# Start of the MLP phase pulled into the attention tail, with piece transposes and their copies issued in pairs over four SBUF buffers

A Trainium2 kernel in raw Bass, reviewed for correctness before it was run.

## The reference

~~~python
import numpy as np
import jax
import jax.numpy as jnp
def _softmax(x, axis=-1):
    return jax.nn.softmax(x, axis=axis)
def _gelu(x):
    return jax.nn.gelu(x, approximate=True)
def _silu(x):
    return jax.nn.silu(x)
def _sigmoid(x):
    return jax.nn.sigmoid(x)
def _layernorm(x, axis=-1, eps=1e-05):
    m = jnp.mean(x, axis=axis, keepdims=True)
    v = jnp.var(x, axis=axis, keepdims=True)
    return (x - m) / jnp.sqrt(v + eps)
def _scatter_add(tgt, idx, src, axis=0):
    return tgt.at[idx].add(src)
def _segment_sum(src, seg, n):
    return jax.ops.segment_sum(src, seg, n)
kernel_name = 'mk_conv_seq_d1_conv_nhwc128_r2_d59a15'
def setup_inputs(seed: int=0):
    np.random.seed(seed)
    _w = jnp.asarray
    def _rec_inputs():
        import jax
        import jax.numpy as jnp
        _gk = jax.random.key(seed)
        x = -0.000125 + 0.9999 * jax.random.normal(jax.random.fold_in(_gk, 1), (32, 32, 32, 64), jnp.float32)
        return x
    x = _rec_inputs()
    def _L0_conv_setup():
        import jax, jax.numpy as jnp
        import numpy as np
        W_DIM = 8
        SHIFT = 4
        HEADS = 4
        def _rel_pos_index(w):
            coords = np.stack(np.meshgrid(np.arange(w), np.arange(w), indexing='ij'))
            flat = coords.reshape(2, -1)
            rel = flat[:, :, None] - flat[:, None, :]
            rel = rel.transpose(1, 2, 0) + (w - 1)
            return rel[..., 0] * (2 * w - 1) + rel[..., 1]
        def _shift_mask(H, W, w, s):
            img = np.zeros((H, W), dtype=np.int32)
            cnt = 0
            for hs in (slice(0, -w), slice(-w, -s), slice(-s, None)):
                for ws in (slice(0, -w), slice(-w, -s), slice(-s, None)):
                    img[hs, ws] = cnt
                    cnt += 1
            win = img.reshape(H // w, w, W // w, w).transpose(0, 2, 1, 3).reshape(-1, w * w)
            diff = win[:, None, :] - win[:, :, None]
            return np.where(diff != 0, -1000000000.0, 0.0).astype(np.float32)
        def _ln(x, g, b):
            mu = x.mean(-1, keepdims=True)
            var = x.var(-1, keepdims=True)
            return (x - mu) / jnp.sqrt(var + 1e-05) * g + b
        def _window_partition(x, w):
            B, H, W, C = x.shape
            x = x.reshape(B, H // w, w, W // w, w, C).transpose(0, 1, 3, 2, 4, 5)
            return x.reshape(-1, w * w, C)
        def _window_reverse(win, w, B, H, W):
            C = win.shape[-1]
            x = win.reshape(B, H // w, W // w, w, w, C).transpose(0, 1, 3, 2, 4, 5)
            return x.reshape(B, H, W, C)
        key = jax.random.key(seed)
        ks = jax.random.split(key, 6)
        B, H, W, C = (32, 32, 32, 64)
        d_ff = 4 * C
        return {'x': jax.random.normal(ks[0], (B, H, W, C), jnp.float32), 'ln1_g': jnp.ones((C,), jnp.float32), 'ln1_b': jnp.zeros((C,), jnp.float32), 'qkv_w': jax.random.normal(ks[1], (C, 3 * C), jnp.float32) * 0.02, 'qkv_b': jnp.zeros((3 * C,), jnp.float32), 'proj_w': jax.random.normal(ks[2], (C, C), jnp.float32) * 0.02, 'proj_b': jnp.zeros((C,), jnp.float32), 'rpb': jax.random.normal(ks[3], ((2 * W_DIM - 1) ** 2, HEADS), jnp.float32) * 0.02, 'ln2_g': jnp.ones((C,), jnp.float32), 'ln2_b': jnp.zeros((C,), jnp.float32), 'fc1_w': jax.random.normal(ks[4], (C, d_ff), jnp.float32) * 0.02, 'fc1_b': jnp.zeros((d_ff,), jnp.float32), 'fc2_w': jax.random.normal(ks[5], (d_ff, C), jnp.float32) * 0.02, 'fc2_b': jnp.zeros((C,), jnp.float32)}
    _L0_conv_all = _L0_conv_setup()
    _L0_conv_in = {k: v for k, v in _L0_conv_all.items() if k in ('ln1_g', 'ln1_b', 'qkv_w', 'qkv_b', 'proj_w', 'proj_b', 'rpb', 'ln2_g', 'ln2_b', 'fc1_w', 'fc1_b', 'fc2_w', 'fc2_b')}
    del _L0_conv_all
    return {'x': x, 'L0_conv_ln1_g': _L0_conv_in['ln1_g'], 'L0_conv_ln1_b': _L0_conv_in['ln1_b'], 'L0_conv_qkv_w': _L0_conv_in['qkv_w'], 'L0_conv_qkv_b': _L0_conv_in['qkv_b'], 'L0_conv_proj_w': _L0_conv_in['proj_w'], 'L0_conv_proj_b': _L0_conv_in['proj_b'], 'L0_conv_rpb': _L0_conv_in['rpb'], 'L0_conv_ln2_g': _L0_conv_in['ln2_g'], 'L0_conv_ln2_b': _L0_conv_in['ln2_b'], 'L0_conv_fc1_w': _L0_conv_in['fc1_w'], 'L0_conv_fc1_b': _L0_conv_in['fc1_b'], 'L0_conv_fc2_w': _L0_conv_in['fc2_w'], 'L0_conv_fc2_b': _L0_conv_in['fc2_b']}
def reference(x, L0_conv_ln1_g, L0_conv_ln1_b, L0_conv_qkv_w, L0_conv_qkv_b, L0_conv_proj_w, L0_conv_proj_b, L0_conv_rpb, L0_conv_ln2_g, L0_conv_ln2_b, L0_conv_fc1_w, L0_conv_fc1_b, L0_conv_fc2_w, L0_conv_fc2_b):
    import jax
    import jax.numpy as jnp
    def _L0_conv_ref(x, ln1_g, ln1_b, qkv_w, qkv_b, proj_w, proj_b, rpb, ln2_g, ln2_b, fc1_w, fc1_b, fc2_w, fc2_b):
        import jax, jax.numpy as jnp
        import numpy as np
        W_DIM = 8
        SHIFT = 4
        HEADS = 4
        def _rel_pos_index(w):
            coords = np.stack(np.meshgrid(np.arange(w), np.arange(w), indexing='ij'))
            flat = coords.reshape(2, -1)
            rel = flat[:, :, None] - flat[:, None, :]
            rel = rel.transpose(1, 2, 0) + (w - 1)
            return rel[..., 0] * (2 * w - 1) + rel[..., 1]
        def _shift_mask(H, W, w, s):
            img = np.zeros((H, W), dtype=np.int32)
            cnt = 0
            for hs in (slice(0, -w), slice(-w, -s), slice(-s, None)):
                for ws in (slice(0, -w), slice(-w, -s), slice(-s, None)):
                    img[hs, ws] = cnt
                    cnt += 1
            win = img.reshape(H // w, w, W // w, w).transpose(0, 2, 1, 3).reshape(-1, w * w)
            diff = win[:, None, :] - win[:, :, None]
            return np.where(diff != 0, -1000000000.0, 0.0).astype(np.float32)
        def _ln(x, g, b):
            mu = x.mean(-1, keepdims=True)
            var = x.var(-1, keepdims=True)
            return (x - mu) / jnp.sqrt(var + 1e-05) * g + b
        def _window_partition(x, w):
            B, H, W, C = x.shape
            x = x.reshape(B, H // w, w, W // w, w, C).transpose(0, 1, 3, 2, 4, 5)
            return x.reshape(-1, w * w, C)
        def _window_reverse(win, w, B, H, W):
            C = win.shape[-1]
            x = win.reshape(B, H // w, W // w, w, w, C).transpose(0, 1, 3, 2, 4, 5)
            return x.reshape(B, H, W, C)
        B, H, W, C = x.shape
        w, s, nh = (W_DIM, SHIFT, HEADS)
        hd = C // nh
        N = w * w
        nW = H // w * (W // w)
        h = _ln(x, ln1_g, ln1_b)
        h = jnp.roll(h, (-s, -s), axis=(1, 2))
        win = _window_partition(h, w)
        qkv = win @ qkv_w + qkv_b
        q, k, v = jnp.split(qkv, 3, axis=-1)
        nB = win.shape[0]
        q = q.reshape(nB, N, nh, hd)
        k = k.reshape(nB, N, nh, hd)
        v = v.reshape(nB, N, nh, hd)
        attn = jnp.einsum('bnhd,bmhd->bhnm', q, k) * hd ** (-0.5)
        bias = rpb[jnp.asarray(_rel_pos_index(w))]
        attn = attn + bias.transpose(2, 0, 1)[None]
        mask = jnp.asarray(_shift_mask(H, W, w, s))
        attn = attn.reshape(B, nW, nh, N, N) + mask[None, :, None]
        attn = jax.nn.softmax(attn.reshape(nB, nh, N, N), axis=-1)
        out = jnp.einsum('bhnm,bmhd->bnhd', attn, v).reshape(nB, N, C)
        out = out @ proj_w + proj_b
        out = _window_reverse(out, w, B, H, W)
        out = jnp.roll(out, (s, s), axis=(1, 2))
        x = x + out
        h2 = _ln(x, ln2_g, ln2_b)
        h2 = jax.nn.gelu(h2 @ fc1_w + fc1_b) @ fc2_w + fc2_b
        return x + h2
    def _gn(v, G=32, eps=1e-05):
        B_, H_, W_, C_ = v.shape
        g = v.reshape(B_, H_, W_, G, C_ // G)
        m = jnp.mean(g, axis=(1, 2, 4), keepdims=True)
        s = jnp.var(g, axis=(1, 2, 4), keepdims=True)
        return ((g - m) / jnp.sqrt(s + eps)).reshape(v.shape)
    def _ln_c(v, eps=1e-06):
        m = jnp.mean(v, axis=-1, keepdims=True)
        s = jnp.var(v, axis=-1, keepdims=True)
        return (v - m) / jnp.sqrt(s + eps)
    def _ln_t(v, eps=1e-05):
        m = jnp.mean(v, axis=-1, keepdims=True)
        s = jnp.var(v, axis=-1, keepdims=True)
        return (v - m) / jnp.sqrt(s + eps)
    def _to_tokens(v):
        B_, H_, W_, C_ = v.shape
        return v.reshape(B_, H_ * W_, C_)
    def _from_tokens(t, like):
        return t.reshape(like.shape)
    x = _L0_conv_ref(x, L0_conv_ln1_g, L0_conv_ln1_b, L0_conv_qkv_w, L0_conv_qkv_b, L0_conv_proj_w, L0_conv_proj_b, L0_conv_rpb, L0_conv_ln2_g, L0_conv_ln2_b, L0_conv_fc1_w, L0_conv_fc1_b, L0_conv_fc2_w, L0_conv_fc2_b)
    return x
_drawn_inputs = setup_inputs
def setup_inputs(seed=0):
    import zlib
    import numpy as np
    out = dict(_drawn_inputs(seed))
    spreads = {'L0_conv_ln1_g': (1.0, 0.6),
     'L0_conv_ln1_b': (0.0, 0.8),
     'L0_conv_qkv_b': (0.0, 0.499),
     'L0_conv_proj_b': (0.0, 0.1),
     'L0_conv_ln2_g': (1.0, 0.6),
     'L0_conv_ln2_b': (0.0, 2.0),
     'L0_conv_fc1_b': (0.0, 0.482),
     'L0_conv_fc2_b': (0.0, 0.1)}
    factors = {'L0_conv_qkv_w': 8.0, 'L0_conv_proj_w': 3.509, 'L0_conv_rpb': 8.0}
    for name, (base, spread) in spreads.items():
        noise = np.random.default_rng([zlib.crc32(name.encode()), seed]).standard_normal(out[name].shape)
        drawn = base * np.exp(spread * noise) if base else spread * noise
        out[name] = jnp.asarray(drawn.astype(out[name].dtype))
    for name, factor in factors.items():
        out[name] = (out[name] * factor).astype(out[name].dtype)
    return out
~~~

## The kernel before

This version passed the check below.

Parts that the change does not touch are left out, as marked.

~~~python
from contextlib import ExitStack
import numpy as np
import concourse.bass as bass
from concourse import mybir
F32 = mybir.dt.float32
ACT = mybir.ActivationFunctionType
ALU = mybir.AluOpType
AXX = mybir.AxisListType.X
P = 128
BATCH, SIDE, C = 32, 32, 64
WIN, SHIFT, HEADS = 8, 4, 4
HD = C // HEADS
N = WIN * WIN
FF = 4 * C
GI = P // SIDE
GROUPS = BATCH // GI
ROW = SIDE * C
PIECE = WIN * C
PIECES = ROW // PIECE
STEPS = 2 * GI
PAIRS = STEPS * GROUPS
BANK = 512
IMG = 4 * P
S = GROUPS * PIECES
EPS = 1e-5
NEG = -1e9
VW = 2 * (HD + 1)
BY_COLUMN = np.arange(N).reshape(WIN, WIN).T.reshape(-1)
# ... lines 29 to 33 left out
def shift_masks():
    region = np.zeros((SIDE, SIDE), np.int32)
    parts = (slice(0, -WIN), slice(-WIN, -SHIFT), slice(-SHIFT, None))
    for a, hs in enumerate(parts):
        for b, ws in enumerate(parts):
# ... lines 39 to 47 left out
TR, PV, OUT = 1, 2, 3
TAIL = OUT + 1
# ... lines 50 to 56 left out
def all_tasks():
    found = [(-1, "XT", 0, 0), (-1, "XT", 0, 1), (-1, "QK", 0, 0), (-1, "V", 0, 0), (-1, "QK", 0, 1)]
    for g in range(GROUPS):
        for s, kind, i in group_tasks(g == 0, g == GROUPS - 1):
            of = g + 1 if kind == "XT" or i >= GI else g - 1 if kind == "Y" else g
            found.append((STEPS * g + s, kind, of, i % GI))
    return found + [(PAIRS + OUT + 0.5, "Y", GROUPS - 1, w) for w in range(2)]
TASKS = all_tasks()
BEFORE = {task[1:]: before[1:] for before, task in zip(TASKS, TASKS[1:])}
COUNT = {task[1:]: sum(other[1] == task[1] for other in TASKS[:t + 1]) for t, task in enumerate(TASKS)}
def tasks_at(n):
    return [task[1:] for task in TASKS if task[0] == n]
LN_STEPS = {"sum": (-4, -4, -3, -2), "mean": (-4, None, -3, -2), "centre": (-4, -4, -3, -2),
            "square": (-2, -1, 0, 1), "square_sum": (-1, 0, 1, 2), "rstd": (-1, 0, 1, 2),
            "scale": (0, 1, 2, 3)}
LN_STEPS_FIRST = {"sum": (-1,) * 4, "mean": (-1, None, -1, -1), "centre": (-1,) * 4,
                  "square": (-1,) * 4, "square_sum": (0,) * 4, "rstd": (0, 0, 1, 1),
                  "scale": (1, 1, 2, 2)}
def ln_at(stage, n):
    found = []
    for group in range(1, GROUPS + 1):
        steps = LN_STEPS_FIRST if group == 1 else LN_STEPS
        found += [(group, i) for i, at in enumerate(steps[stage])
                  if at is not None and STEPS * (group - 1) + at == n]
    return found
PARAM_COLUMNS = [("wqkv", 3 * P), ("gain", 2), ("shift", 2), ("bqkv", 3), ("turn", 2), ("bf1", 2), ("bproj", C),
                 ("bf2", C), ("rpb", HEADS * N), ("mask", 2 * P), ("proj", C), ("w1", 2 * P),
                 ("w2", 2 * C)]
def build(nc, x_d, params_d, out_d):
    with ExitStack() as ctx:
        def sb(name, *shape, dtype=F32):
            return ctx.enter_context(nc.sbuf_tensor(name, [P, *shape], dtype))
        def sem(name):
            return ctx.enter_context(nc.semaphore(name))
        def psum(name, banks):
            return ctx.enter_context(nc.psum_tensor(name, [P, banks * BANK], F32))
# ... lines 93 to 95 left out
        work2 = psum("work", 2)
        work = [work2[:, 0:BANK], work2[:, BANK:2 * BANK]]
        outs, outsT = outs2[:, 0:BANK], outs2[:, BANK:2 * BANK]
        x = sb("x", GROUPS * ROW)
        xn = sb("xn", ROW)
        xT = [sb(f"xT{i}", GI * IMG) for i in range(2)]
        qT = [sb(f"qT{i}", IMG) for i in range(2)]
        kT = [sb(f"kT{i}", IMG) for i in range(2)]
        kX = [sb(f"kX{i}", 2, IMG) for i in range(2)]
        vX = [sb(f"vX{i}", 32, VW) for i in range(2)]
        probs = [sb(f"probs{i}", 2 * BANK) for i in range(4)]
        probsT = [sb(f"probsT{i}", 2 * BANK) for i in range(2)]
        o_rows = [sb(f"o_rows{i}", 2 * P) for i in range(2)]
        oT = [sb(f"oT{i}", GI * IMG) for i in range(2)]
        negmax = [sb(f"negmax{i}", 16) for i in range(4)]
        inverse = [sb(f"inverse{i}", 16) for i in range(2)]
        squares = [sb(f"squares{i}", PIECE) for i in range(PIECES)]
        stat_sum = sb("stat_sum", SIDE)
        stat_mean = sb("stat_mean", SIDE)
        stat_sq = sb("stat_sq", SIDE)
        stat_var = sb("stat_var", SIDE)
        stat_rstd = sb("stat_rstd", SIDE)
        minus_half = sb("minus_half", SIDE)
        one_over_c = sb("one_over_c", SIDE)
        eps = sb("eps", SIDE)
        ident = sb("ident", P)
        v_bias = sb("v_bias", P)
        y_bias = sb("y_bias", C)
        bias = sb("bias", 3, BANK)
        params = sb("params", sum(width for _, width in PARAM_COLUMNS))
        def param(name):
            at = 0
            for other, width in PARAM_COLUMNS:
                if other == name:
                    return params[:, at:at + width]
                at += width
        wraw = param("wqkv").rearrange("q (t o) -> q t o", t=3)
        w1raw = param("w1")
        w2 = param("w2").rearrange("q (t o) -> q t o", t=2)
        rpb, mask = param("rpb"), param("mask")
        gain, shift, bqkv_raw, bf1_raw = (param(k) for k in ("gain", "shift", "bqkv", "bf1"))
        turn = param("turn")
        bproj, bf2, proj = param("bproj"), param("bf2"), param("proj")
        wqkv = sb("wqkv", 3, P)
        w1 = sb("w1", FF)
        bqkv = sb("bqkv", 2)
        bf1 = sb("bf1", 2)
        xT2 = [sb(f"xT2_{i}", BANK) for i in range(2)]
        hidden = [[probs[2 * i + half] for half in range(2)] for i in range(2)]
        xT2_bank = [scores[:, 0:BANK], scores[:, BANK:2 * BANK]]
        fc1_bank = [trans, outs2]
        x_loaded, params_in = [sem(f"x_loaded{i}") for i in range(2)], sem("params_in")
        pool_ready, zeroed, vX_zeroed = sem("pool_ready"), sem("zeroed"), sem("vX_zeroed")
        params_ready, bias_made = sem("params_ready"), sem("bias_made")
        y_bias_summed, y_bias_made = sem("y_bias_summed"), sem("y_bias_made")
        y_biased, bf2_added = sem("y_biased"), sem("bf2_added")
        w1_ready, biases_summed = sem("w1_ready"), sem("biases_summed")
        scores_ready, scores_taken = sem("scores_ready"), sem("scores_taken")
        negmax_ready, shifted, probs_ready = sem("negmax_ready"), sem("shifted"), sem("probs_ready")
        trans_ready, trans_copied = sem("trans_ready"), sem("trans_copied")
        outs_ready, inverse_ready, outs_taken = sem("outs_ready"), sem("inverse_ready"), sem("outs_taken")
        oT_ready, oT_copied = sem("oT_ready"), sem("oT_copied")
        work_ready = {kind: sem(f"{kind}_ready") for kind in ("XT", "QK", "V", "Y")}
        xT_copied, k_copied, q_copied = sem("xT_copied"), sem("k_copied"), sem("q_copied")
        first_keys = sem("first_keys")
        v_copied, y_added = sem("v_copied"), sem("y_added")
        work_taken = {"XT": xT_copied, "QK": q_copied, "V": v_copied, "Y": y_added}
        kX_loaded = [sem(f"kX_loaded{i}") for i in range(2)]
        ln_sum, ln_mean, ln_centred = sem("ln_sum"), sem("ln_mean"), sem("ln_centred")
        ln_squares, ln_sq, ln_var = sem("ln_squares"), sem("ln_sq"), sem("ln_var")
        ln_rstd, xn_ready = sem("ln_rstd"), sem("xn_ready")
        xT2_ready, xT2_copied = sem("xT2_ready"), sem("xT2_copied")
        fc1_ready, gelu_done = sem("fc1_ready"), sem("gelu_done")
        y2_ready, out_ready, stored = sem("y2_ready"), sem("out_ready"), sem("stored")
        xn_v = xn[:, :].rearrange("q (p c w f) -> q p c w f", p=2, c=WIN, w=2)
        def first_half(G, i):
            before = (i - 1) % PIECES
            return (xn_v[:, before // 2, SHIFT:WIN, before % 2, :],
                    x[:, G * ROW + i * PIECE:][:, 0:SHIFT * C], i * WIN, SHIFT)
        def second_half(G, i):
            return (xn_v[:, i // 2, 0:SHIFT, i % 2, :],
                    x[:, G * ROW + i * PIECE + SHIFT * C:][:, 0:SHIFT * C], i * WIN + SHIFT, SHIFT)
        def halves(G, i):
            found = [first_half(G, i)] if i else []
            found.append(second_half(G, i))
            return found + ([first_half(G, 0)] if i == PIECES - 1 else [])
        CENTRED = (2, 3, 4, 4)
        COPIES = 2 * GI
        KX_DMAS = 4
# ... lines 185 to 188 left out
        MEANS = 1 + 3 * (GROUPS - 1)
        block = ctx.enter_context(nc.Block())
        def rows_of(hbm, g, c0=0, c1=SIDE):
            for a in range(GI):
                for r0, r1, s0 in ((0, SIDE - SHIFT, SHIFT), (SIDE - SHIFT, SIDE, 0)):
                    rows = hbm[g * GI + a:g * GI + a + 1, s0:s0 + r1 - r0, c0:c1]
                    yield (x[SIDE * a + r0:SIDE * a + r1, g * ROW + c0 * C:g * ROW + c1 * C],
                           rows.rearrange("o r c f -> (o r) (c f)"))
        @block.sync
        def _(sp):
# ... lines 199 to 214 left out
            sp.wait_ge(zeroed, 2)
            for n in range(-1, PAIRS):
                g, s = divmod(n, STEPS)
                for kind, of, i in tasks_at(n) + tasks_at(n + 0.5):
                    if kind == "QK" and (of, i) != (0, 0):
                        spread_keys(of, i)
                if n in (1, STEPS - 2):
                    load(2 if n == 1 else 3)
                if g > 0 and s == 2 and g + 3 < GROUPS:
                    load(g + 3)
            stores = 0
            for g in range(GROUPS):
                last = g == GROUPS - 1
                for i in range(PIECES):
                    if i < PIECES - 1 and not last:
# ... lines 230 to 237 left out
        def _(pool):
# ... lines 239 to 253 left out
            def rstd(u, j, pieces=1):
                cols = slice(j * WIN, (j + pieces) * WIN)
                pool.wait_ge(ln_sq, u + 1)
                nc.gpsimd.tensor_tensor(stat_var[:, cols], stat_sq[:, cols], eps[:, cols], ALU.add)\
# ... lines 258 to 269 left out
            def centre2(s):
                r = s % PIECES
                mean(S + s + 1, MEANS + s + 1, slice(r * WIN, (r + 1) * WIN))
                if s >= PIECES:
                    pool.wait_ge(xT2_ready, s - 3)
                centre(xn[:, r * PIECE:(r + 1) * PIECE].rearrange("q (a f) -> q a f", f=C),
                       x[:, s * PIECE:(s + 1) * PIECE], r * WIN, WIN).then_inc(ln_centred, 1)
            mean(PIECES, 1, slice(0, SIDE))
            centre(*first_half(0, 0))
            centre(*second_half(0, 0)).then_inc(ln_centred, 1)
# ... lines 280 to 287 left out
            def norm(n):
                for group, i in ln_at("scale", n):
                    scale(PIECES * group + i, i)
                for group, i in ln_at("mean", n):
                    if group < GROUPS:
                        a, b = ((0, 2), None, (2, 3), (3, 4))[i]
                        mean(PIECES * group + b, means_before(group, i), slice(a * WIN, b * WIN))
                for group, i in ln_at("centre", n):
                    if group == GROUPS:
                        if i == 0:
                            pool.wait_ge(work_ready["XT"], COUNT["XT", GROUPS - 1, 1])
                        centre2(i)
                        continue
# ... lines 301 to 307 left out
            norm(-1)
            for n in range(PAIRS):
                shift_pair(n)
                norm(n)
# ... lines 312 to 317 left out
        def _(dve):
# ... lines 319 to 322 left out
            def square_sum(u, r):
                dve.wait_ge(ln_squares, u + 1)
                nc.vector.tensor_reduce(stat_sq[:, r * WIN:(r + 1) * WIN],
                                        squares[r % PIECES][:, :].rearrange("q (a f) -> q a f", f=C),
                                        AXX, ALU.add).then_inc(ln_sq, 1)
            def scale_rows(u, j):
                dve.wait_ge(ln_rstd, u + 1)
                chunk = xn[:, j * PIECE:(j + 1) * PIECE].rearrange("q (a f) -> q a f", f=C)
# ... lines 331 to 363 left out
            for j in range(PIECES):
                scale_rows(j, j)
                if j >= 2:
                    continue
# ... lines 368 to 397 left out
            def norm(n):
                for group, i in ln_at("square_sum", n):
                    square_sum(PIECES * group + i, i)
                for group, i in ln_at("sum", n):
                    if group == GROUPS:
                        sum2(i)
                        continue
# ... lines 405 to 416 left out
            def add_y(of, w):
                dve.wait_ge(work_ready["Y"], COUNT["Y", of, w])
                dve.wait_ge(y_biased, 2 * (of + 1))
                rows = x[:, of * ROW:(of + 1) * ROW]
                if w == 0:
                    dst = rows.rearrange("q (p c) -> q p c", p=2)[:, :, SHIFT * C:SHIFT * C + PIECE]
                    src = work2[:, :].rearrange("q (p c) -> q p c", p=2)
                    nc.vector.tensor_tensor(dst, src, dst, ALU.add).then_inc(y_added, 1)
                    return
                for bank, c0, col, n in ((0, 0, WIN + SHIFT, WIN), (1, 0, SIDE - SHIFT, SHIFT),
                                         (1, SHIFT, 0, SHIFT)):
                    dst = rows[:, col * C:(col + n) * C]
                    done = nc.vector.tensor_tensor(dst, work[bank][:, c0 * C:(c0 + n) * C], dst,
                                                   ALU.add)
                done.then_inc(y_added, 1)
            nc.vector.tensor_scalar(w1[:, :], w1raw[:, :], gain[:, 1:2], None, ALU.mult)\
              .then_inc(w1_ready, 1)
            dve.wait_ge(y_bias_made, 1)
            norm(-1)
            dve.wait_ge(params_ready, 5)
            dve.wait_ge(work_ready["QK"], 1)
            for odd in range(2):
                nc.vector.tensor_scalar(kX[0][:, odd, :], work[1], bqkv[:, 1:2], turn[:, odd:odd + 1],
                                        ALU.add, ALU.mult).then_inc(first_keys, 1)
            for n in range(PAIRS + TAIL):
                if n < PAIRS:
                    bias_and_max(n)
                if 0 <= n - OUT < PAIRS:
                    divide(n - OUT)
                for kind, of, i in tasks_at(n - 0.5):
                    if kind == "Y":
                        add_y(of, i)
                norm(n)
                if n < PAIRS and n % STEPS in (3, 5):
                    add_y_bias(n // STEPS, (n % STEPS - 3) // 2)
            for kind, of, i in tasks_at(PAIRS + TAIL - 0.5):
                add_y(of, i)
            dve.wait_ge(y_added, COUNT["Y", GROUPS - 1, 1])
            for s in range(S + 2):
                if s >= 2:
                    dve.wait_ge(y2_ready, s - 1)
                    dve.wait_ge(bf2_added, s - 1)
                    dst = x[:, (s - 2) * PIECE:(s - 1) * PIECE]
                    nc.vector.tensor_tensor(dst, work[s % 2], dst, ALU.add).then_inc(out_ready, 1)
                if s + 4 < S:
                    sum2(s + 4)
                if PIECES <= s + 2 < S:
                    scale_rows(S + s + 2, (s + 2) % PIECES)
                if PIECES <= s + 3 < S:
                    square_sum(S + s + 3, (s + 3) % PIECES)
                if s < S:
                    dve.wait_ge(ln_centred, S + s + 1)
                    dst = x[:, s * PIECE:(s + 1) * PIECE].rearrange("q (a f) -> q a f", f=C)
                    nc.vector.tensor_tensor(dst, dst, bf2[:, :].unsqueeze(1).to_broadcast([P, WIN, C]),
                                            ALU.add).then_inc(bf2_added, 1)
        @block.scalar
        def _(act):
            def square(u, j, centred):
                act.wait_ge(ln_centred, centred)
                if u >= PIECES:
                    act.wait_ge(ln_sq, u - PIECES + 1)
                nc.scalar.activation(squares[j % PIECES][:, :], xn[:, j * PIECE:(j + 1) * PIECE], ACT.Square,
                                     scale=float(C) ** -0.5).then_inc(ln_squares, 1)
            def take(kind, of, i):
                par = i % 2
                act.wait_ge(work_ready[kind], COUNT[kind, of, i])
                if kind == "XT":
                    dst = xT[of % 2][:, :].rearrange("q (i p c r) -> q p c i r", p=2, r=WIN, c=WIN)
                    nc.scalar.activation(dst[:, i],
                                         work2[:, :].rearrange("q (c i r) -> q c i r", c=WIN, r=WIN),
                                         ACT.Copy).then_inc(xT_copied, 1)
                elif kind == "QK":
                    if (of, i) != (0, 0):
                        nc.scalar.activation(kT[par][:, :], work[1], ACT.Identity, bias=bqkv[:, 1:2])\
                          .then_inc(k_copied, 1)
                    nc.scalar.activation(qT[par][:, :], work[0], ACT.Identity, bias=bqkv[:, 0:1],
                                         scale=float(HD) ** -0.5).then_inc(q_copied, 1)
                elif kind == "V":
                    for p in range(2):
                        half = slice(N * p, N * (p + 1))
                        src = work2[half, :].rearrange("q (w a) -> q w a", w=2)[:, :, 0:4 * C]
                        dst = vX[par][half, :, (HD + 1) * p:(HD + 1) * p + HD]
                        done = nc.scalar.activation(
                            dst.rearrange("q (w a) d -> q w a d", w=2),
                            src.rearrange("q w (a d) -> q w a d", d=HD), ACT.Copy)
                    done.then_inc(v_copied, 1)
            for j in range(PIECES):
                square(j, j, PIECES)
            act.wait_ge(biases_summed, 1)
            nc.scalar.activation(bqkv[:, 1:2], scores[:, 1:2], ACT.Copy).then_inc(params_ready, 1)
            nc.scalar.activation(v_bias[:, :], scores[:, 2:3].to_broadcast([P, P]), ACT.Copy)\
              .then_inc(params_ready, 1)
            nc.scalar.activation(bqkv[:, 0:1], scores[:, 0:1], ACT.Copy, scale=float(HD) ** -0.5)\
              .then_inc(params_ready, 1)
            nc.scalar.activation(bf1[:, :], scores[:, 3:5], ACT.Copy).then_inc(params_ready, 1)
            act.wait_ge(zeroed, 2)
            def squares_of(n):
                for group, j in ln_at("square", n):
                    u = PIECES * group + j
                    square(u, j, u + 1 if group == GROUPS else PIECES * group + CENTRED[j])
            for kind, of, i in tasks_at(-1):
                take(kind, of, i)
            squares_of(-1)
            def exp(n):
                act.wait_ge(shifted, n + 1)
                nc.scalar.activation(probs[n % 4][:, :], probs[n % 4][:, :], ACT.Exp)\
                  .then_inc(probs_ready, 1)
            def copy_trans(n):
                act.wait_ge(trans_ready, n + 1)
                nc.scalar.activation(probsT[n % 2][:, :], trans[:, :], ACT.Copy)\
                  .then_inc(trans_copied, 1)
            def copy_oT(n):
                act.wait_ge(oT_ready, n + 1)
                g, s = divmod(n, STEPS)
                dst = oT[g % 2][:, :].rearrange("q (a i r) -> q i a r", i=2 * STEPS, r=WIN)
                nc.scalar.activation(
                    dst[:, 2 * s:2 * s + 2],
                    outsT[:, 0:2 * P].rearrange("q (i a r) -> q i a r", i=2, r=WIN), ACT.Copy)\
                  .then_inc(oT_copied, 1)
            for n in range(PAIRS + TAIL):
                if n < PAIRS:
                    exp(n)
                squares_of(n)
                for kind, of, i in tasks_at(n):
                    take(kind, of, i)
                if 0 <= n - TR < PAIRS:
                    copy_trans(n - TR)
                if 0 <= n - OUT < PAIRS:
                    copy_oT(n - OUT)
                for kind, of, i in tasks_at(n + 0.5):
                    if kind != "Y":
                        take(kind, of, i)
            def copy_xT2(s):
                act.wait_ge(xT2_ready, s + 1)
                nc.scalar.activation(xT2[s % 2][:, :], xT2_bank[s % 2], ACT.Copy)\
                  .then_inc(xT2_copied, 1)
            def gelu(s):
                for half in range(2):
                    act.wait_ge(fc1_ready, 2 * s + half + 1)
                    nc.scalar.activation(hidden[s % 2][half][:, :], fc1_bank[half][:, :],
                                         ACT.Gelu_apprx_tanh, bias=bf1[:, half:half + 1])\
                      .then_inc(gelu_done, 1)
            copy_xT2(0)
            for s in range(S):
                if s + 1 < S:
                    copy_xT2(s + 1)
                gelu(s)
                if PIECES <= s + 3 < S:
                    square(S + s + 3, (s + 3) % PIECES, S + s + 4)
        @block.tensor
        def _(pe):
            def mm(out, lhsT, rhs, start=True, stop=True):
                return nc.tensor.matmul(out, lhsT, rhs, start=start, stop=stop)
            def copied(kind, of, i):
                pe.wait_ge(work_taken[kind], COUNT[kind, of, i])
            def fill(kind, of, i):
                if (kind, of, i) in BEFORE:
                    copied(*BEFORE[kind, of, i])
                    if BEFORE[kind, of, i] == ("QK", 0, 0):
                        pe.wait_ge(first_keys, 2)
                if kind == "XT":
                    for half in range(2):
                        pe.wait_ge(xn_ready, PIECES * of + 2 * i + half + 1)
                        for k in range(4):
                            jj = 8 * i + 4 * half + k
                            done = nc.tensor.transpose(work[half][:, k * P:(k + 1) * P],
                                                       xn[:, jj * P:(jj + 1) * P], ident[:, :])
                elif kind == "QK":
                    if i == 0:
                        copied("XT", of, 1)
                    for w in range(2):
                        rows = slice(C * w, C * (w + 1))
                        for t in range(2):
                            half = w if t == 0 or (of, i) == (0, 0) else 1 - w
                            done = mm(work[t][C * half:C * (half + 1), :],
                                      wqkv[rows, t, C * w:C * (w + 1)],
                                      xT[of % 2][rows, i * IMG:(i + 1) * IMG])
                elif kind == "V":
                    for wi in range(4):
                        for p in range(2):
                            at = i * IMG + wi * P + p * N
                            for w in range(2):
                                rows = slice(C * w, C * (w + 1))
                                done = mm(work[w][N * p:N * (p + 1), wi * C:(wi + 1) * C],
                                          xT[of % 2][rows, at:at + N], wqkv[rows, 2, C * w:C * (w + 1)])
                elif kind == "Y":
                    if i == 0:
                        pe.wait_ge(oT_copied, STEPS * (of + 1))
                    for c in range(WIN):
                        for half in range(2):
                            at = (WIN * i + c) * P + half * C
                            for p in range(2):
                                rows = slice(C * p, C * (p + 1))
                                done = mm(work[p][C * half:C * (half + 1), c * C:(c + 1) * C],
                                          oT[of % 2][rows, at:at + C], proj[rows, :])
                done.then_inc(work_ready[kind], 1)
            pe.wait_ge(params_in, 16)
            pe.wait_ge(pool_ready, 2)
            for t in range(3):
                mm(scores[:, t:t + 1], wraw[:, t, :], shift[:, 0:1], stop=False)
                mm(scores[:, t:t + 1], ident[:, :], bqkv_raw[:, t:t + 1], start=False)
            for t in range(2):
                mm(scores[:, 3 + t:4 + t], w1raw[0:C, t * P:(t + 1) * P], shift[0:C, 1:2], stop=False)
                done = mm(scores[:, 3 + t:4 + t], ident[:, :], bf1_raw[:, t:t + 1], start=False)
            done.then_inc(biases_summed, 1)
            def warm(n):
                for _ in range(n):
                    mm(trans[:, 0:BANK], ident[:, :], params[:, 0:BANK])
            pe.wait_ge(params_ready, 5)
            mm(outs[:, 0:C], v_bias[0:C, :], proj[0:C, :]).then_inc(y_bias_summed, 1)
            def score(n):
                image, k = divmod(n, 2)
                two = image % 2
                if k == 0:
                    if image:
                        pe.wait_ge(kX_loaded[two], 16 * KX_DMAS * ((image + 1) // 2))
                    else:
                        pe.wait_ge(first_keys, 2)
                    copied("QK", image // GI, image % GI)
                if n:
                    pe.wait_ge(scores_taken, n)
                for u in range(2):
                    for p in range(2):
                        at = (2 * k + u) * P + p * N
                        for w in range(2):
                            for hh in range(2):
                                rows = slice(32 * (2 * w + hh), 32 * (2 * w + hh + 1))
                                out = scores[w * N:(w + 1) * N, hh * BANK + u * 256:][:, 0:256]\
                                    .rearrange("q (h p m) -> q p h m", h=2, p=2)[:, p]
                                done = mm(out, qT[two][rows, at:at + N], kX[two][rows, :, at:at + N])
                done.then_inc(scores_ready, 1)
            def transpose_probs(n):
                pe.wait_ge(probs_ready, n + 1)
                if n:
                    pe.wait_ge(trans_copied, n)
                for t in range(8):
                    done = nc.tensor.transpose(trans[:, t * P:(t + 1) * P],
                                               probs[n % 4][:, t * P:(t + 1) * P], ident[:, :])
                done.then_inc(trans_ready, 1)
            def weigh(n):
                image, k = divmod(n, 2)
                if k == 0:
                    copied("V", image // GI, image % GI)
                pe.wait_ge(trans_copied, n + 1)
                if n:
                    pe.wait_ge(outs_taken, n)
                else:
                    pe.wait_ge(y_bias_made, 1)
                for u in range(2):
                    for h in range(HEADS):
                        for w in range(2):
                            at = (u * HEADS + h) * P + w * N
                            row = (w * 4 + 2 * k + u) * HEADS + h
                            out = outs[w * N:(w + 1) * N, u * HEADS * VW:(u + 1) * HEADS * VW]\
                                .rearrange("q (p h d) -> q p h d", p=2, h=HEADS)[:, :, h]
                            done = mm(out, probsT[n % 2][:, at:at + N], vX[image % 2][:, row, :])
                done.then_inc(outs_ready, 1)
            def transpose_o(n):
                pe.wait_ge(outs_taken, n + 1)
                if n:
                    pe.wait_ge(oT_copied, n)
                for u in range(2):
                    done = nc.tensor.transpose(outsT[:, u * P:(u + 1) * P],
                                               o_rows[n % 2][:, u * P:(u + 1) * P], ident[:, :])
                done.then_inc(oT_ready, 1)
            def transpose_piece(s):
                pe.wait_ge(xn_ready, S + s + 1)
                if s >= 2:
                    pe.wait_ge(xT2_copied, s - 1)
                else:
                    pe.wait_ge(scores_taken, PAIRS)
                for k in range(4):
                    at = s % PIECES * PIECE + k * P
                    done = nc.tensor.transpose(xT2_bank[s % 2][:, k * P:(k + 1) * P],
                                               xn[:, at:at + P], ident[:, :])
                done.then_inc(xT2_ready, 1)
            for kind, of, i in tasks_at(-1):
                if kind == "XT":
                    warm(2)
                fill(kind, of, i)
                if (kind, i) == ("QK", 0):
                    score(0)
            for n in range(PAIRS + TAIL):
                if n + 1 < PAIRS:
                    score(n + 1)
                for kind, of, i in tasks_at(n):
                    fill(kind, of, i)
                if 0 <= n - PV < PAIRS:
                    weigh(n - PV)
                if 0 <= n - TR < PAIRS:
                    transpose_probs(n - TR)
                if 0 <= n - OUT < PAIRS:
                    transpose_o(n - OUT)
                for kind, of, i in tasks_at(n + 0.5):
                    fill(kind, of, i)
                if n in (PAIRS, PAIRS + 1):
                    transpose_piece(n - PAIRS)
            pe.wait_ge(w1_ready, 1)
            pe.wait_ge(trans_copied, PAIRS)
            pe.wait_ge(oT_copied, PAIRS)
            copied("Y", GROUPS - 1, 1)
            def fc1(s):
                pe.wait_ge(xT2_copied, s + 1)
                for half in range(2):
                    if s:
                        pe.wait_ge(gelu_done, 2 * s - 1 + half)
                    for w in range(2):
                        rows = slice(C * w, C * (w + 1))
                        done = mm(fc1_bank[half][:, w * BANK:(w + 1) * BANK],
                                  w1[rows, half * P:(half + 1) * P], xT2[s % 2][rows, :])
                    done.then_inc(fc1_ready, 1)
            def fc2(s):
                if s >= 2:
                    pe.wait_ge(out_ready, s - 1)
                pe.wait_ge(gelu_done, 2 * s + 2)
                for k in range(4):
                    for w in range(2):
                        to = (2 * k + w) * C
                        for half in range(2):
                            for part in range(2):
                                at = w * BANK + k * P + part * C
                                done = mm(work[s % 2][C * part:C * (part + 1), to:to + C],
                                          hidden[s % 2][half][:, at:at + C], w2[:, half, :],
                                          start=half == 0, stop=half == 1)
                done.then_inc(y2_ready, 1)
            for s in range(S + 1):
                if 2 <= s + 1 < S:
                    transpose_piece(s + 1)
                if s < S:
                    fc1(s)
                if s:
                    fc2(s - 1)
def pack_params(ln1_g, ln1_b, qkv_w, qkv_b, proj_w, proj_b, rpb, ln2_g, ln2_b, fc1_w, fc1_b, fc2_w,
                fc2_b):
    def twice(a):
        return np.concatenate([a, a])
    turns = np.arange(C).reshape(2, 2, HD).transpose(0, 2, 1).reshape(-1)
    order = np.stack([turns, turns, np.arange(C)]) + C * np.arange(3)[:, None]
    qkv_w, qkv_b = qkv_w[:, order.reshape(-1)], qkv_b[order.reshape(-1)]
    wqkv = np.zeros((2, C, 3, 2, C), np.float32)
    for k in range(2):
        wqkv[k, :, :, k] = qkv_w.reshape(C, 3, C)
    columns = {
        "wqkv": wqkv.reshape(P, 3 * P), "w1": twice(fc1_w), "proj": twice(proj_w),
        "w2": fc2_w.reshape(2, P, C).transpose(1, 0, 2).reshape(P, 2 * C),
        "gain": twice(np.stack([ln1_g, ln2_g], 1)), "shift": twice(np.stack([ln1_b, ln2_b], 1)),
        "bqkv": twice(qkv_b.reshape(3, C).T), "bf1": fc1_b.reshape(2, P).T,
        "bproj": np.tile(proj_b, (P, 1)), "bf2": np.tile(fc2_b, (P, 1)),
        "rpb": twice(rpb[rel_pos_index()].transpose(0, 2, 1).reshape(N, HEADS * N)),
        "mask": shift_masks(), "turn": np.arange(P)[:, None] % 2 == np.arange(2),
    }
    return np.ascontiguousarray(np.concatenate([columns[name] for name, _ in PARAM_COLUMNS], 1))
def kernel(**inputs):
    import concourse.bacc as bacc
    from concourse.bass_utils import run_bass_kernel_spmd
    x = np.ascontiguousarray(inputs["x"])
    params = pack_params(**{name.removeprefix("L0_conv_"): np.asarray(a)
                            for name, a in inputs.items() if name != "x"})
    nc = bacc.Bacc("TRN2", target_bir_lowering=False, num_devices=1)
    x_d = nc.dram_tensor("in_x", x.shape, F32, kind="ExternalInput").ap()
    params_d = nc.dram_tensor("in_params", params.shape, F32, kind="ExternalInput").ap()
    out_d = nc.dram_tensor("out", x.shape, F32, kind="ExternalOutput").ap()
    build(nc, x_d, params_d, out_d)
    r = run_bass_kernel_spmd(nc, [{"in_x": x, "in_params": params}], core_ids=[0])
    return r.results[0]["out"]
~~~

## The change

The change overlaps the start of the MLP phase with the end of attention. The first two transposed pieces are copied out of PSUM inside the tail iterations, and the first fc1 is issued around the last projection as soon as its PSUM banks are free. In steady state, piece transposes and their copies go in pairs on odd trips, with `xT2` widened to four buffers. VectorE scales the next piece before it adds the fc2 output, so that the earlier transposes find their rows ready.

~~~diff
--- before.py
+++ after.py
@@ -139,9 +139,9 @@
         wqkv = sb("wqkv", 3, P)
         w1 = sb("w1", FF)
         bqkv = sb("bqkv", 2)
         bf1 = sb("bf1", 2)
-        xT2 = [sb(f"xT2_{i}", BANK) for i in range(2)]
+        xT2 = [sb(f"xT2_{i}", BANK) for i in range(4)]
         hidden = [[probs[2 * i + half] for half in range(2)] for i in range(2)]
         xT2_bank = [scores[:, 0:BANK], scores[:, BANK:2 * BANK]]
         fc1_bank = [trans, outs2]
         x_loaded, params_in = [sem(f"x_loaded{i}") for i in range(2)], sem("params_in")
@@ -452,17 +452,17 @@
             for kind, of, i in tasks_at(PAIRS + TAIL - 0.5):
                 add_y(of, i)
             dve.wait_ge(y_added, COUNT["Y", GROUPS - 1, 1])
             for s in range(S + 2):
+                if PIECES <= s + 2 < S:
+                    scale_rows(S + s + 2, (s + 2) % PIECES)
                 if s >= 2:
                     dve.wait_ge(y2_ready, s - 1)
                     dve.wait_ge(bf2_added, s - 1)
                     dst = x[:, (s - 2) * PIECE:(s - 1) * PIECE]
                     nc.vector.tensor_tensor(dst, work[s % 2], dst, ALU.add).then_inc(out_ready, 1)
                 if s + 4 < S:
                     sum2(s + 4)
-                if PIECES <= s + 2 < S:
-                    scale_rows(S + s + 2, (s + 2) % PIECES)
                 if PIECES <= s + 3 < S:
                     square_sum(S + s + 3, (s + 3) % PIECES)
                 if s < S:
                     dve.wait_ge(ln_centred, S + s + 1)
@@ -532,8 +532,12 @@
                 nc.scalar.activation(
                     dst[:, 2 * s:2 * s + 2],
                     outsT[:, 0:2 * P].rearrange("q (i a r) -> q i a r", i=2, r=WIN), ACT.Copy)\
                   .then_inc(oT_copied, 1)
+            def copy_xT2(s):
+                act.wait_ge(xT2_ready, s + 1)
+                nc.scalar.activation(xT2[s % 4][:, :], xT2_bank[s % 2], ACT.Copy)\
+                  .then_inc(xT2_copied, 1)
             for n in range(PAIRS + TAIL):
                 if n < PAIRS:
                     exp(n)
                 squares_of(n)
@@ -545,23 +549,22 @@
                     copy_oT(n - OUT)
                 for kind, of, i in tasks_at(n + 0.5):
                     if kind != "Y":
                         take(kind, of, i)
-            def copy_xT2(s):
-                act.wait_ge(xT2_ready, s + 1)
-                nc.scalar.activation(xT2[s % 2][:, :], xT2_bank[s % 2], ACT.Copy)\
-                  .then_inc(xT2_copied, 1)
+                if n in (PAIRS, PAIRS + 1):
+                    copy_xT2(n - PAIRS)
             def gelu(s):
                 for half in range(2):
                     act.wait_ge(fc1_ready, 2 * s + half + 1)
                     nc.scalar.activation(hidden[s % 2][half][:, :], fc1_bank[half][:, :],
                                          ACT.Gelu_apprx_tanh, bias=bf1[:, half:half + 1])\
                       .then_inc(gelu_done, 1)
-            copy_xT2(0)
             for s in range(S):
-                if s + 1 < S:
-                    copy_xT2(s + 1)
                 gelu(s)
+                if s % 2:
+                    for t in (s + 1, s + 2):
+                        if t < S:
+                            copy_xT2(t)
                 if PIECES <= s + 3 < S:
                     square(S + s + 3, (s + 3) % PIECES, S + s + 4)
         @block.tensor
         def _(pe):
@@ -689,8 +692,17 @@
                     at = s % PIECES * PIECE + k * P
                     done = nc.tensor.transpose(xT2_bank[s % 2][:, k * P:(k + 1) * P],
                                                xn[:, at:at + P], ident[:, :])
                 done.then_inc(xT2_ready, 1)
+            def fc1(s, half):
+                pe.wait_ge(xT2_copied, s + 1)
+                if s:
+                    pe.wait_ge(gelu_done, 2 * s - 1 + half)
+                for w in range(2):
+                    rows = slice(C * w, C * (w + 1))
+                    done = mm(fc1_bank[half][:, w * BANK:(w + 1) * BANK],
+                              w1[rows, half * P:(half + 1) * P], xT2[s % 4][rows, :])
+                done.then_inc(fc1_ready, 1)
             for kind, of, i in tasks_at(-1):
                 if kind == "XT":
                     warm(2)
                 fill(kind, of, i)
@@ -708,24 +720,17 @@
                 if 0 <= n - OUT < PAIRS:
                     transpose_o(n - OUT)
                 for kind, of, i in tasks_at(n + 0.5):
                     fill(kind, of, i)
+                    if (kind, of, i) == ("Y", GROUPS - 1, 0):
+                        fc1(0, 1)
                 if n in (PAIRS, PAIRS + 1):
                     transpose_piece(n - PAIRS)
-            pe.wait_ge(w1_ready, 1)
-            pe.wait_ge(trans_copied, PAIRS)
-            pe.wait_ge(oT_copied, PAIRS)
+                if n == PAIRS + OUT - 1:
+                    pe.wait_ge(w1_ready, 1)
+                    pe.wait_ge(trans_copied, PAIRS)
+                    fc1(0, 0)
             copied("Y", GROUPS - 1, 1)
-            def fc1(s):
-                pe.wait_ge(xT2_copied, s + 1)
-                for half in range(2):
-                    if s:
-                        pe.wait_ge(gelu_done, 2 * s - 1 + half)
-                    for w in range(2):
-                        rows = slice(C * w, C * (w + 1))
-                        done = mm(fc1_bank[half][:, w * BANK:(w + 1) * BANK],
-                                  w1[rows, half * P:(half + 1) * P], xT2[s % 2][rows, :])
-                    done.then_inc(fc1_ready, 1)
             def fc2(s):
                 if s >= 2:
                     pe.wait_ge(out_ready, s - 1)
                 pe.wait_ge(gelu_done, 2 * s + 2)
@@ -738,15 +743,17 @@
                                 done = mm(work[s % 2][C * part:C * (part + 1), to:to + C],
                                           hidden[s % 2][half][:, at:at + C], w2[:, half, :],
                                           start=half == 0, stop=half == 1)
                 done.then_inc(y2_ready, 1)
-            for s in range(S + 1):
-                if 2 <= s + 1 < S:
-                    transpose_piece(s + 1)
+            for s in range(1, S + 1):
                 if s < S:
-                    fc1(s)
-                if s:
-                    fc2(s - 1)
+                    for half in range(2):
+                        fc1(s, half)
+                if s % 2:
+                    for t in (s + 1, s + 2):
+                        if t < S:
+                            transpose_piece(t)
+                fc2(s - 1)
 def pack_params(ln1_g, ln1_b, qkv_w, qkv_b, proj_w, proj_b, rpb, ln2_g, ln2_b, fc1_w, fc1_b, fc2_w,
                 fc2_b):
     def twice(a):
         return np.concatenate([a, a])
~~~

## The check

The check is the build for the chip, then a run in the instruction-level simulator with its race detector on. The run must end, and the outputs must be finite and agree with the reference within bounds. The ways it can end:

A. it passes
B. a data race: two accesses to the same memory (SBUF, PSUM or DRAM) that nothing orders, a PSUM bank conflict among them
C. a semaphore race: a wait that different increments can meet, or an increment or clear that is not ordered with a wait and can change what the wait sees
D. deadlock or hang: instructions wait on each other for ever, whether the build finds the cycle, the simulator stops, or the run times out
E. NaN or inf turns up in an output or on the way
F. wrong values: finite, but they differ from the reference by more than the check allows
G. a read of memory that was never written or still holds another tile's data, or an access out of bounds
H. the build refuses the kernel: no space, an operand or instruction that the hardware rules do not allow, or a check of the builder such as low-precision accumulation
I. the chip stops the program with an error

## The review, before the run

Constants: PAIRS = 64, TAIL = 4, S = 32, PIECES = 4. The tail loop runs to n = 67, and the last Y tasks sit at 67.5.

**`trans` reused by `fc1(0, 0)`.** This is issued at the end of n = 66, after `pe.wait_ge(trans_copied, PAIRS)`. The last transposes into `trans` are pair 63 at n = 64. `w1_ready` is waited on there too. Safe.

**`outs2` reused by `fc1(0, 1)`.** The explicit `pe.wait_ge(oT_copied, PAIRS)` is gone. `fc1(0, 1)` directly follows `fill("Y", 7, 0)`, which executes `pe.wait_ge(oT_copied, STEPS * (of + 1))`, that is 64. The VectorE reads of `outs` are covered because `transpose_o(63)` at n = 66 waited for `outs_taken` 64. Both banks are free.

**`work` banks.** `copied("Y", GROUPS - 1, 1)` still stands before the first `fc2`. `fc1(0, 1)` between the two Y fills does not touch `work`.

**Tail deadlock.** ScalarE's `copy_xT2(0)` at n = 64 needs `transpose_piece(0)` from TensorE's n = 64. That TensorE trip needs only ScalarE work up to n = 63. `copy_xT2(1)` at n = 65 likewise needs ScalarE only up to n = 64. `copy_oT(63)` at n = 66 follows. No cycle.

**`xT2_bank` (scores banks).** Pieces 0 and 1 wait for `scores_taken` 64. Piece t ≥ 2 waits for `xT2_copied` t−1, so copy t−2 has left that bank.

**`xT2[s % 4]`.** Copy t overwrites piece t−4. It follows `gelu(s)` with s = t−1 or t−2, and that gelu waited for `fc1_ready` 2s+2. `fc1(t-4)` is earlier in TensorE order. Safe.

**fc1 banks and `hidden`.** `fc1(s, half)` waits for `gelu_done` 2s−1+half, exactly the gelu of the same half one trip earlier. `gelu(0)` overwrites `probs[0]` and `probs[1]` after an fc1 that follows the last `transpose_probs`. `gelu(2)` follows `fc1(2, …)`, which comes after `fc2(0)` on TensorE.

**Coverage.** TensorE transposes 2,3 at s = 1 through 30,31 at s = 29. ScalarE copies the same pairs at the same odd s, plus 0 and 1 in the tail, giving 32 each. `fc1_ready` and `gelu_done` reach 64; `fc2` runs 0 to 31.

**Steady-state deadlock.** At odd s, TensorE waits for `xn_ready` S+s+3 before `fc2(s-1)`. That needs `scale_rows(S+s+2)`, now first in VectorE trip s.
- It needs `square_sum(S+s+2)` from VectorE trip s−1.
- That needs ScalarE's `square` from trip s−1, after `gelu(s-1)`, whose fc1 is already issued.
- VectorE trip s−1 adds `fc2(s-3)`, also already issued.
- GpSimd's `centre2(s+2)` waits for `xT2_ready` s−1, long met.

**Least trusted place.** In VectorE trip s, `scale_rows(S+s+2)` now precedes `sum2(s+4)`, and the final GpSimd loop is not shown. If GpSimd ran `centre2(s+4)` before `rstd(S+s+2)`, the two engines would wait on each other. The natural pairing follows VectorE production: `centre2(s+4)` with `rstd(S+s+3)`. Then `rstd(S+s+2)` comes after only `centre2(s+3)`, whose sum was made in trip s−1, and no cycle forms. The other pairing would have stalled VectorE behind a GpSimd centre on every old trip, so it is unlikely.

**`xn` and statistics.** `scale_rows` depended on no wait in the output add or `sum2`. Its own `ln_rstd` wait and the earlier `square_sum` order it after the GpSimd centre and the ScalarE square. `sum2` only moves later relative to it.

**Space and numerics.** SBUF comes to about 187 KiB per partition with the two extra 2 KiB buffers, under the roughly 208 KiB usable that the Trainium skill's SBUF page gives. The arithmetic, matmul flags and operand shapes are unchanged.

Chances: A 82%, B 5%, C 1%, D 8%, E 0.5%, F 1.5%, G 1%, H 0.5%, I 0.5%.

Forecast: A

## The result

The version passed the check. It also gave the right result on a Trainium2 chip.

## Which parts matter

Each of these was run through the same check:

- the change without its part at lines 712 to 748 (from `if n in (PAIRS, PAIRS + 1):`) of the kernel before: gave wrong values ("output 0 (32, 32, 32, 64): relative error 2.476e-02 (under 2e-2 is asked for); farthest at (24, 29, 30, 8): -1.4875683784484863 for -1.7737616300582886")

## Why

**Slot of `xT2`.** ScalarE writes `xT2[s % 4][:, :]` in `copy_xT2`, and TensorE reads `xT2[s % 4][rows, :]` in `fc1`. Both use the piece number and the same modulus, and `pe.wait_ge(xT2_copied, s + 1)` orders them.

The run with lines 712 to 748 put back shows what a mismatch does. That part restores an `fc1` that reads `xT2[s % 2]`, while ScalarE keeps writing slots modulo 4.
- Every semaphore count is still met, so the run ends.
- `fc1(2)` and `fc1(3)` read slots 0 and 1, which still hold pieces 0 and 1. Copy 4 into slot 0 comes only after `gelu(3)`, which waited for `fc1(3)`.
- Pieces with s mod 4 of 2 or 3 therefore get the row data of piece s−2.

The reported point agrees. Image 24 is in group 6 and column 30 is in piece 3, so s = 6·4 + 3 = 27 and 27 mod 4 = 3. The residual path is untouched, which fits an error only slightly over the bound.

**Overwriting a slot.** Copies s+1 and s+2 follow `gelu(s)`, which waited for `fc1_ready` 2s+2, so `fc1(s)` and all earlier ones have finished reading. By the same reasoning two slots would also be safe in this order (not run). What has to hold is that writer and reader agree.

**`outs2` under `fc1(0, 1)`.** The old explicit `pe.wait_ge(oT_copied, PAIRS)` is removed. `fc1(0, 1)` comes directly after `fill("Y", GROUPS - 1, 0)`, and that call runs `pe.wait_ge(oT_copied, STEPS * (of + 1))` with 8·8 = 64. Had it been issued beside `fc1(0, 0)` at n = 66, it could have written `outsT` while `copy_oT(63)` was still reading it (not run).

**`trans` under `fc1(0, 0)`.** `if n == PAIRS + OUT - 1:` is n = 66, and `pe.wait_ge(trans_copied, PAIRS)` stands before it. The last probability transposes are issued at n = 64.

**The tail.** TensorE issues `transpose_piece(0)` at n = 64 and `transpose_piece(1)` at n = 65. ScalarE's copies stand at the end of the same trips, after `copy_trans` and `copy_oT`. In these trips, TensorE's trip n needs only ScalarE's work up to trip n−1. The rows of the first two pieces are scheduled by `ln_at("scale", n)` at n = 56 and 57.

**Steady state.** At odd s TensorE issues `fc1(s, half)`, then transposes s+1 and s+2, then `fc2(s-1)`. From s = 3 on, the second transpose needs `scale_rows(S + s + 2)` in VectorE's trip s; the first four pieces were scheduled during attention. The last add that VectorE has to pass before it is the one for `fc2(s-3)`, which TensorE issued two trips earlier. In the printed code, no wait there is met only by work that stands behind TensorE's own wait. TensorE and ScalarE each handle pieces 0 to 31 once, in the same order.

**Not settled.** The final GpSimd loop is left out above, so its order is vouched for only by the run that ended. Moving `scale_rows` and widening `xT2` were not tried alone. No timing is shown.

## On a chip

The version also gave the right result on a Trainium2 chip, so nothing about its correctness on that run stays open. The Trainium skill's PSUM page says accesses by two different engines to one bank and quadrant that overlap in time raise an error on silicon, so each early reuse of `trans`, `outs2` and `scores` must rest on a semaphore, as the code does, and not on timing. Whether the earlier start saves time is not shown.

## The review in hindsight

The forecast was right. The steps that decided it were the coverage count (the same pieces on the same odd trips, 32 each), the trace of the steady-state waits, and noticing that the `oT_copied` wait removed by the change is still made inside `fill("Y", 7, 0)`.

There is one small gap. Under `xT2[s % 4]` the review argued only about overwriting: "Copy t overwrites piece t−4." It did not state as a separate check that `fc1` indexes the ring with the same modulus as `copy_xT2`. The run without the TensorE part shows that this agreement carries the values, since losing it meets every count and still gives wrong numbers. The printed change has `% 4` on both sides, so the conclusion stands.

The hidden GpSimd loop was rightly named as the least trusted place, but it was closed by likelihood ("so it is unlikely") and not by a line. The passing run closes it.

## What to carry to other kernels

When the depth of a buffer ring changes, check that every writer and every reader on every engine uses the new modulus. A semaphore counts pieces and does not know slots, so a mismatch can meet all waits and end in wrong values, as the run with the old TensorE part did. When a wait disappears from a moved block, look for the line that still makes it, and confirm that it stands before the first reuse of that bank.
